# Rework of value-projection PSUM placement, PE/ACT/DVE ordering around the mixing step, and the closing sigmoid of the raw Bass recommender attention kernel

A Trainium2 kernel in raw Bass, reviewed for correctness before it was run.

## The reference

~~~python
import numpy as np
import jax
import jax.numpy as jnp
def _softmax(x, axis=-1):
    return jax.nn.softmax(x, axis=axis)
def _gelu(x):
    return jax.nn.gelu(x, approximate=True)
def _silu(x):
    return jax.nn.silu(x)
def _sigmoid(x):
    return jax.nn.sigmoid(x)
def _layernorm(x, axis=-1, eps=1e-05):
    m = jnp.mean(x, axis=axis, keepdims=True)
    v = jnp.var(x, axis=axis, keepdims=True)
    return (x - m) / jnp.sqrt(v + eps)
def _scatter_add(tgt, idx, src, axis=0):
    return tgt.at[idx].add(src)
def _segment_sum(src, seg, n):
    return jax.ops.segment_sum(src, seg, n)
kernel_name = 'mk_rec_standalone_d1_rec_r8_6722cf'
def setup_inputs(seed: int=0):
    np.random.seed(seed)
    _w = jnp.asarray
    def _rec_inputs():
        import jax
        import jax.numpy as jnp
        _rk = jax.random.key(seed)
        r_num_features = -0.00338568 + 1.0005 * jax.random.normal(jax.random.fold_in(_rk, 1), (2048, 13), jnp.float32)
        r_cat_features = jnp.stack([jax.random.randint(jax.random.fold_in(jax.random.fold_in(_rk, 2), 0), (2048,), 0, 1250, jnp.int32), jax.random.randint(jax.random.fold_in(jax.random.fold_in(_rk, 2), 1), (2048,), 0, 1250, jnp.int32), jax.random.randint(jax.random.fold_in(jax.random.fold_in(_rk, 2), 2), (2048,), 0, 1250, jnp.int32), jax.random.randint(jax.random.fold_in(jax.random.fold_in(_rk, 2), 3), (2048,), 0, 1250, jnp.int32), jax.random.randint(jax.random.fold_in(jax.random.fold_in(_rk, 2), 4), (2048,), 0, 1250, jnp.int32), jax.random.randint(jax.random.fold_in(jax.random.fold_in(_rk, 2), 5), (2048,), 0, 1250, jnp.int32), jax.random.randint(jax.random.fold_in(jax.random.fold_in(_rk, 2), 6), (2048,), 0, 1250, jnp.int32), jax.random.randint(jax.random.fold_in(jax.random.fold_in(_rk, 2), 7), (2048,), 0, 1250, jnp.int32), jax.random.randint(jax.random.fold_in(jax.random.fold_in(_rk, 2), 8), (2048,), 0, 1250, jnp.int32), jax.random.randint(jax.random.fold_in(jax.random.fold_in(_rk, 2), 9), (2048,), 1, 1250, jnp.int32), jax.random.randint(jax.random.fold_in(jax.random.fold_in(_rk, 2), 10), (2048,), 1, 9999, jnp.int32), jax.random.randint(jax.random.fold_in(jax.random.fold_in(_rk, 2), 11), (2048,), 0, 1250, jnp.int32), jax.random.randint(jax.random.fold_in(jax.random.fold_in(_rk, 2), 12), (2048,), 0, 1250, jnp.int32), jax.random.randint(jax.random.fold_in(jax.random.fold_in(_rk, 2), 13), (2048,), 0, 9999, jnp.int32), jax.random.randint(jax.random.fold_in(jax.random.fold_in(_rk, 2), 14), (2048,), 0, 1250, jnp.int32), jax.random.randint(jax.random.fold_in(jax.random.fold_in(_rk, 2), 15), (2048,), 0, 1250, jnp.int32), jax.random.randint(jax.random.fold_in(jax.random.fold_in(_rk, 2), 16), (2048,), 1, 1250, jnp.int32), jax.random.randint(jax.random.fold_in(jax.random.fold_in(_rk, 2), 17), (2048,), 0, 1250, jnp.int32), jax.random.randint(jax.random.fold_in(jax.random.fold_in(_rk, 2), 18), (2048,), 1, 1250, jnp.int32), jax.random.randint(jax.random.fold_in(jax.random.fold_in(_rk, 2), 19), (2048,), 0, 1250, jnp.int32), jax.random.randint(jax.random.fold_in(jax.random.fold_in(_rk, 2), 20), (2048,), 0, 1250, jnp.int32), jax.random.randint(jax.random.fold_in(jax.random.fold_in(_rk, 2), 21), (2048,), 1, 1250, jnp.int32), jax.random.randint(jax.random.fold_in(jax.random.fold_in(_rk, 2), 22), (2048,), 0, 1250, jnp.int32), jax.random.randint(jax.random.fold_in(jax.random.fold_in(_rk, 2), 23), (2048,), 1, 1250, jnp.int32), jax.random.randint(jax.random.fold_in(jax.random.fold_in(_rk, 2), 24), (2048,), 2, 1250, jnp.int32), jax.random.randint(jax.random.fold_in(jax.random.fold_in(_rk, 2), 25), (2048,), 1, 1250, jnp.int32)], axis=1)
        return (r_num_features, r_cat_features)
    r_num_features, r_cat_features = _rec_inputs()
    def _L0_rec_setup():
        import jax, jax.numpy as jnp
        import numpy as np
        B, NUM_NUM, NUM_CAT, VOCAB = (2048, 13, 26, 1250)
        E, L, H = (64, 3, 2)
        F = NUM_NUM + NUM_CAT
        D = E // H
        def _interact(x, wq, wk, wv, wo, wres):
            b, f, e = x.shape
            Q = (x @ wq.T).reshape(b, f, H, D)
            K = (x @ wk.T).reshape(b, f, H, D)
            V = (x @ wv.T).reshape(b, f, H, D)
            scores = jnp.einsum('bqhd,bkhd->bhqk', Q, K) / jnp.sqrt(jnp.float32(D))
            attn = jax.nn.softmax(scores, axis=-1)
            out = jnp.einsum('bhqk,bkhd->bqhd', attn, V).reshape(b, f, e)
            return out @ wo.T + x @ wres.T
        key = jax.random.key(seed)
        ks = jax.random.split(key, 12)
        s = 0.05
        return {'num_features': jax.random.normal(ks[0], (B, NUM_NUM), dtype=jnp.float32), 'cat_features': jax.random.randint(ks[1], (B, NUM_CAT), 0, VOCAB), 'W_num': jax.random.normal(ks[2], (NUM_NUM, E), dtype=jnp.float32) * s, 'b_num': jax.random.normal(ks[3], (NUM_NUM, E), dtype=jnp.float32) * s, 'cat_tables': jax.random.normal(ks[4], (NUM_CAT, VOCAB, E), dtype=jnp.float32) * s, 'W_Q': jax.random.normal(ks[5], (L, E, E), dtype=jnp.float32) * s, 'W_K': jax.random.normal(ks[6], (L, E, E), dtype=jnp.float32) * s, 'W_V': jax.random.normal(ks[7], (L, E, E), dtype=jnp.float32) * s, 'W_O': jax.random.normal(ks[8], (L, E, E), dtype=jnp.float32) * s, 'W_Res': jax.random.normal(ks[9], (L, E, E), dtype=jnp.float32) * s, 'W_final': jax.random.normal(ks[10], (1, F * E), dtype=jnp.float32) * s, 'b_final': jax.random.normal(ks[11], (1,), dtype=jnp.float32) * s}
    _L0_rec_all = _L0_rec_setup()
    _L0_rec_in = {k: v for k, v in _L0_rec_all.items() if k in ('W_num', 'b_num', 'cat_tables', 'W_Q', 'W_K', 'W_V', 'W_O', 'W_Res', 'W_final', 'b_final')}
    del _L0_rec_all
    return {'r_num_features': r_num_features, 'r_cat_features': r_cat_features, 'L0_rec_W_num': _L0_rec_in['W_num'], 'L0_rec_b_num': _L0_rec_in['b_num'], 'L0_rec_cat_tables': _L0_rec_in['cat_tables'], 'L0_rec_W_Q': _L0_rec_in['W_Q'], 'L0_rec_W_K': _L0_rec_in['W_K'], 'L0_rec_W_V': _L0_rec_in['W_V'], 'L0_rec_W_O': _L0_rec_in['W_O'], 'L0_rec_W_Res': _L0_rec_in['W_Res'], 'L0_rec_W_final': _L0_rec_in['W_final'], 'L0_rec_b_final': _L0_rec_in['b_final']}
def reference(r_num_features, r_cat_features, L0_rec_W_num, L0_rec_b_num, L0_rec_cat_tables, L0_rec_W_Q, L0_rec_W_K, L0_rec_W_V, L0_rec_W_O, L0_rec_W_Res, L0_rec_W_final, L0_rec_b_final):
    import jax
    import jax.numpy as jnp
    def _L0_rec_ref(num_features, cat_features, W_num, b_num, cat_tables, W_Q, W_K, W_V, W_O, W_Res, W_final, b_final):
        import jax, jax.numpy as jnp
        import numpy as np
        B, NUM_NUM, NUM_CAT, VOCAB = (2048, 13, 26, 1250)
        E, L, H = (64, 3, 2)
        F = NUM_NUM + NUM_CAT
        D = E // H
        def _interact(x, wq, wk, wv, wo, wres):
            b, f, e = x.shape
            Q = (x @ wq.T).reshape(b, f, H, D)
            K = (x @ wk.T).reshape(b, f, H, D)
            V = (x @ wv.T).reshape(b, f, H, D)
            scores = jnp.einsum('bqhd,bkhd->bhqk', Q, K) / jnp.sqrt(jnp.float32(D))
            attn = jax.nn.softmax(scores, axis=-1)
            out = jnp.einsum('bhqk,bkhd->bqhd', attn, V).reshape(b, f, e)
            return out @ wo.T + x @ wres.T
        num_emb = num_features[:, :, None] * W_num[None] + b_num[None]
        cat_emb = cat_tables[jnp.arange(NUM_CAT), cat_features]
        x = jnp.concatenate([num_emb, cat_emb], axis=1)
        for l in range(L):
            x = _interact(x, W_Q[l], W_K[l], W_V[l], W_O[l], W_Res[l])
        flat = x.reshape(x.shape[0], -1)
        logits = flat @ W_final.T + b_final
        return jax.nn.sigmoid(logits.squeeze(-1))
    y = _L0_rec_ref(r_num_features, r_cat_features, L0_rec_W_num, L0_rec_b_num, L0_rec_cat_tables, L0_rec_W_Q, L0_rec_W_K, L0_rec_W_V, L0_rec_W_O, L0_rec_W_Res, L0_rec_W_final, L0_rec_b_final)
    return y
_drawn_inputs = setup_inputs
def setup_inputs(seed=0):
    import zlib
    import numpy as np
    out = dict(_drawn_inputs(seed))
    spreads = {}
    factors = {'r_num_features': 8.0,
     'L0_rec_W_num': 8.0,
     'L0_rec_b_num': 8.0,
     'L0_rec_cat_tables': 8.0,
     'L0_rec_W_Q': 8.0,
     'L0_rec_W_K': 8.0,
     'L0_rec_W_V': 8.0,
     'L0_rec_W_O': 8.0,
     'L0_rec_W_Res': 8.0,
     'L0_rec_W_final': 8.0}
    for name, (base, spread) in spreads.items():
        noise = np.random.default_rng([zlib.crc32(name.encode()), seed]).standard_normal(out[name].shape)
        drawn = base * np.exp(spread * noise) if base else spread * noise
        out[name] = jnp.asarray(drawn.astype(out[name].dtype))
    for name, factor in factors.items():
        out[name] = (out[name] * factor).astype(out[name].dtype)
    return out
~~~

## The kernel before

This version failed with a data race:

~~~text
PsumBankConflict: PSUM bank conflict (core 0): PE WRITE(ps_val) and the earlier PE WRITE(ps_val) both use PSUM bank 1, partitions 0-31, and nothing orders them: the earlier instruction is PE instruction #21 and engine PE is only synchronized with PE instructions through #16. PSUM collision: two Tensor Engine matmuls from different row tiles (stationary operands at SBUF partitions 0 and 64, tiling mode 64x128) write the same PSUM bank quadrant (partitions 0-116 and 0-116) without ordering. The PE array runs different row tiles of one tiling mode concurrently; on trn2 this is NRT error 1004 (PSUM_COLLISION) at 4 or more fp32 columns per matmul and silently wrong sums at 1-2 columns. Order the two with a semaphore wait, or put them on different banks. (neuron-cc's scheduler fences such pairs, in a pass concourse does not run; Tile serializes the accesses to each PSUM bank.)
Prior Instruction I-269 :  PE Matmult wait:S[val_ready]>=R[PE_tmp_260] out=[dt.float32@ps_val_set:[[512, 117], [1, 128]]] in=[dt.float32@val_w_set:[[384, 64], [1, 128]], dt.float32@xt0_set:[[234, 64], [1, 117]]] start_tensor_calc=True stop_tensor_calc=True tile_size=(64, 128) tile_position=(0, 0) 
Current Instruction I-270 :  PE Matmult out=[dt.float32@ps_val_set+128:[[512, 117], [1, 128]]] in=[dt.float32@val_w_set+24576:[[384, 64], [1, 128]], dt.float32@xt0_set+14976:[[234, 64], [1, 117]]] start_tensor_calc=True stop_tensor_calc=True tile_size=(64, 128) tile_position=(64, 0) 
~~~

~~~python
from contextlib import ExitStack
import concourse.bass as bass
from concourse import mybir
F32 = mybir.dt.float32
I32 = mybir.dt.int32
U32 = mybir.dt.uint32
ALU = mybir.AluOpType
ACT = mybir.ActivationFunctionType
AX = mybir.AxisListType.X
B, NUM_NUM, NUM_CAT, VOCAB = 2048, 13, 26, 1250
E, L, H = 64, 3, 2
F = NUM_NUM + NUM_CAT
D = E // H
J = 3
T = 2
G = 2
TOK = J * F
CH = G * T * J
CHUNKS = -(-B // CH)
STEPS = CHUNKS + 1
NT = G * T
COLS = (CHUNKS + 2) * NT
CAT_ROWS = J * NUM_CAT
NUM_ROWS = J * NUM_NUM
P = 128
SCALE = float(D) ** -0.5
WINDOWS = ((0, 1), (2, 0), (1, 2))
W = len(WINDOWS)
def recsys_attention(nc, num, cat, cat_base, w_num, b_num, tables, wq, wk, wv, wo_t, wres_t, w_fin, b_fin, out):
    with ExitStack() as ctx:
        def sb(name, shape, dt=F32):
            return ctx.enter_context(nc.sbuf_tensor(name, shape, dt))
        def bank(name):
            return ctx.enter_context(nc.psum_tensor(name, [P, 512], F32))
        def sem(name):
            return ctx.enter_context(nc.semaphore(name))
        wq_sb = sb("wq_sb", [E, L, E])
        wk_sb = sb("wk_sb", [E, L, T, E])
        wv_sb = sb("wv_sb", [E, L, T, E])
        wo_sb = sb("wo_sb", [E, L, E])
        key_w = sb("key_w", [P, L, H, T, E])
        val_w = sb("val_w", [P, L, H, E])
        res_w = sb("res_w", [P, L, T, E])
        fin_w = sb("fin_w", [P, F])
        fin_b = sb("fin_b", [T, 1])
        neg_b = sb("neg_b", [T, 1])
        num_w = sb("num_w", [NUM_ROWS, E])
        num_b = sb("num_b", [NUM_ROWS, E])
        ident = sb("ident", [P, P])
        same = sb("same", [P, J])
        halves = sb("halves", [P, T])
        cat_sb = sb("cat_sb", [CAT_ROWS, COLS], I32)
        base_sb = sb("base_sb", [CAT_ROWS, 1], I32)
        cat_f = sb("cat_f", [CAT_ROWS, COLS])
        neg_f = sb("neg_f", [CAT_ROWS, COLS])
        base_f = sb("base_f", [CAT_ROWS, 1])
        row_sb = sb("row_sb", [CAT_ROWS, COLS], U32)
        num_sb = sb("num_sb", [NUM_ROWS, COLS])
        rows_now = sb("rows_now", [CAT_ROWS, NT], U32)
        tok_cat = sb("tok_cat", [CAT_ROWS, G, T, E])
        tok_num = sb("tok_num", [NUM_ROWS, G, T, E])
        tok_mul = sb("tok_mul", [NUM_ROWS, G, T, E])
        xt = [sb(f"xt{n}", [P, G, TOK]) for n in range(L)]
        keys = sb("keys", [P, G, J, H, F])
        vals = [sb(f"vals{n}", [TOK, G, T, H, E]) for n in range(L)]
        probs = sb("probs", [P, G, H, J, F])
        top = sb("top", [P, G, J, H])
        den = sb("den", [P, G, H, J])
        inv = sb("inv", [P, G, H, J])
        mix = sb("mix", [TOK, G * H * T, J, F])
        fin_x = sb("fin_x", [P, G, J, F])
        partial = sb("partial", [P, STEPS, G * J])
        ez = sb("ez", [T, STEPS * G * J])
        y = sb("y", [T, STEPS * G * J])
        ps_key, ps_val, ps_s, ps_t = bank("ps_key"), bank("ps_val"), bank("ps_s"), bank("ps_t")
        ps_y = [bank(f"ps_y{g}") for g in range(G)]
        ps_x, ps_w = bank("ps_x"), bank("ps_w")
        loaded = sem("loaded")
        small_loaded = sem("small_loaded")
        cat_loaded = sem("cat_loaded")
        zeroed = sem("zeroed")
        blank = sem("blank")
        const_made = sem("const_made")
        w_prod = sem("w_prod")
        w_kept = sem("w_kept")
        idx_step = sem("idx_step")
        W_LOADS, SMALL_LOADS = 6 + 2, 6
        with nc.Block() as block:
            @block.sync
            def _(sp):
                sp.dma_start(cat_sb[:], cat).then_inc(cat_loaded, 16)
                sp.dma_start(base_sb[:], cat_base).then_inc(cat_loaded, 16)
                sp.dma_start(wq_sb[:], wq.rearrange("l o i -> o l i")).then_inc(loaded, 16)
                sp.dma_start(wo_sb[:], wo_t.rearrange("l o i -> o l i")).then_inc(loaded, 16)
                for t in range(T):
                    sp.dma_start(wk_sb[:, :, t, :], wk.rearrange("l o i -> o l i")).then_inc(loaded, 16)
                    sp.dma_start(wv_sb[:, :, t, :], wv.rearrange("l o i -> o l i")).then_inc(loaded, 16)
                sp.wait_ge(zeroed, 1)
                for t in range(T):
                    sp.dma_start(res_w[E * t:E * (t + 1), :, t, :], wres_t.rearrange("l i o -> i l o")).then_inc(loaded, 16)
            @block.scalar
            def _(act):
                act.dma_start(num_sb[:], num).then_inc(small_loaded, 16)
                act.dma_start(num_w[:], w_num).then_inc(small_loaded, 16)
                act.dma_start(num_b[:], b_num).then_inc(small_loaded, 16)
                for t in range(T):
                    act.dma_start(fin_w[E * t:E * (t + 1), :], w_fin).then_inc(small_loaded, 16)
                act.dma_start(fin_b[:], b_fin).then_inc(small_loaded, 16)
                act.wait_ge(small_loaded, 16 * SMALL_LOADS)
                nc.scalar.mul(neg_b[:], fin_b[:], -1.0).then_inc(const_made, 1)
            @block.gpsimd
            def _(pool):
                nc.gpsimd.memset(res_w[:], 0.0).then_inc(zeroed, 1)
                nc.gpsimd.memset(ident[:], 0.0)
                nc.gpsimd.memset(same[:], 1.0).then_inc(blank, 1)
                pool.wait_ge(blank, 1)
                nc.gpsimd.affine_select(out=ident[:], in_=ident[:], compare_op=ALU.not_equal, fill=1.0, base=0,
                                        pattern=[[-1, P]], channel_multiplier=1)
                nc.gpsimd.affine_select(out=same[:], in_=same[:], compare_op=ALU.is_ge, fill=0.0, base=0,
                                        pattern=[[-F, J]], channel_multiplier=1).then_inc(blank, 1)
                pool.wait_ge(blank, 2)
                nc.gpsimd.affine_select(out=same[:], in_=same[:], compare_op=ALU.is_ge, fill=0.0, base=F - 1,
                                        pattern=[[F, J]], channel_multiplier=-1).then_inc(const_made, 1)
            @block.vector
            def _(dve):
                for x in (*xt, *vals, probs, mix, partial, key_w, halves):
                    nc.vector.memset(x[:], 0.0 if x is not probs else 1.0)
                for x in (ps_s, ps_t, *ps_y):
                    nc.vector.memset(x[:], 0.0)
                nc.vector.memset(keys[:], 0.0).then_inc(w_kept, 1)
                dve.wait_ge(w_kept, 1)
                for t in range(T):
                    nc.vector.memset(halves[E * t:E * (t + 1), t:t + 1], 1.0)
                dve.wait_ge(cat_loaded, 32)
                nc.vector.tensor_copy(base_f[:], base_sb[:])
                nc.vector.tensor_copy(cat_f[:], cat_sb[:]).then_inc(idx_step, 1)
                dve.wait_ge(idx_step, 1)
                nc.vector.tensor_scalar(neg_f[:], cat_f[:], 0.0, float(VOCAB), ALU.is_lt, ALU.mult).then_inc(idx_step, 1)
                dve.wait_ge(idx_step, 2)
                nc.vector.tensor_tensor(neg_f[:], cat_f[:], neg_f[:], ALU.add).then_inc(idx_step, 1)
                dve.wait_ge(idx_step, 3)
                nc.vector.tensor_scalar(cat_f[:], neg_f[:], 0.0, float(VOCAB - 1), ALU.max, ALU.min).then_inc(idx_step, 1)
                dve.wait_ge(idx_step, 4)
                nc.vector.tensor_scalar(row_sb[:], cat_f[:], base_f[:, 0:1], None, ALU.add).then_inc(idx_step, 1)
                for n in range(L):
                    for h in range(H):
                        dve.wait_ge(w_prod, n * H + h + 1)
                        for t in range(T):
                            half = slice(E * t, E * (t + 1))
                            nc.vector.tensor_copy(key_w[half, n, h, t, :], ps_w[half, 0:E])
                        nc.vector.tensor_copy(val_w[:, n, h, :], ps_w[:, E:2 * E]).then_inc(w_kept, 1)
            @block.tensor
            def _(pe):
                pe.wait_ge(loaded, 16 * W_LOADS)
                for n in range(L):
                    for h in range(H):
                        pe.wait_ge(w_kept, 1 + n * H + h)
                        rows = slice(D * h, D * (h + 1))
                        nc.tensor.matmul(ps_w[:, 0:E], wk_sb[rows, n, :, :].rearrange("o t i -> o (t i)"), wq_sb[rows, n, :],
                                         start=True, stop=True)
                        nc.tensor.matmul(ps_w[:, E:2 * E], wv_sb[rows, n, :, :].rearrange("o t i -> o (t i)"), wo_sb[rows, n, :],
                                         start=True, stop=True).then_inc(w_prod, 1)
        rows_set = sem("rows_set")
        mul_done = sem("mul_done")
        gathered = [sem(f"gathered{n}") for n in range(NT)]
        num_ready = sem("num_ready")
        x_turned = sem("x_turned")
        x_ready = sem("x_ready")
        key_done = sem("key_done")
        key_ready = sem("key_ready")
        val_done = sem("val_done")
        val_ready = sem("val_ready")
        s_done = sem("s_done")
        top_ready = sem("top_ready")
        sub_ready = sem("sub_ready")
        exp_ready = sem("exp_ready")
        den_ready = sem("den_ready")
        inv_ready = sem("inv_ready")
        p_ready = sem("p_ready")
        t_done = sem("t_done")
        mix_act = sem("mix_act")
        mix_dve = sem("mix_dve")
        y_done = [sem(f"y_done{g}") for g in range(G)]
        y_used = [sem(f"y_used{g}") for g in range(G)]
        fin_done = sem("fin_done")
        primed = sem("primed")
        tab_rows = tables.rearrange("c v e -> (c v) e")
        probs_r = probs[:].rearrange("p g h j k -> p g j h k")
        mix_t = ps_t[0:TOK, :].rearrange("p (n q) -> p n q", q=E)
        with nc.Block() as block:
            @block.gpsimd
            def _(pool):
                def fetch(i):
                    nc.gpsimd.tensor_copy(rows_now[:], row_sb[:, bass.ds(i * NT, NT)]).then_inc(rows_set, 1)
                    nc.gpsimd.tensor_tensor(
                        tok_mul[:].rearrange("p g t e -> p (g t) e"),
                        num_w[:].unsqueeze(1).to_broadcast([NUM_ROWS, NT, E]),
                        num_sb[:, bass.ds(i * NT, NT)].unsqueeze(2).to_broadcast([NUM_ROWS, NT, E]),
                        ALU.mult).then_inc(mul_done, 1)
                    pool.wait_ge(mul_done, i + 1)
                    nc.gpsimd.tensor_tensor(
                        tok_num[:].rearrange("p g t e -> p (g t) e"), tok_mul[:].rearrange("p g t e -> p (g t) e"),
                        num_b[:].unsqueeze(1).to_broadcast([NUM_ROWS, NT, E]), ALU.add).then_inc(num_ready, 1)
                    pool.wait_ge(rows_set, i + 1)
                    for n in range(NT):
                        pool.indirect_dma_start(
                            out=tok_cat[:, n // T, n % T, :], out_offset=None, in_=tab_rows,
                            in_offset=bass.IndirectOffsetOnAxis(ap=rows_now[:, n:n + 1], axis=0),
                        ).then_inc(gathered[n], 16)
                fetch(0)
                with pool.Fori(0, STEPS) as i:
                    pool.wait_ge(x_turned, i + 1)
                    fetch(i + 1)
                for n in range(NT):
                    pool.wait_ge(gathered[n], 16 * (STEPS + 1))
            @block.tensor
            def _(pe):
                def turn(i):
                    for n in range(NT):
                        pe.wait_ge(gathered[n], 16 * (i + 1))
                    pe.wait_ge(num_ready, i + 1)
                    for g in range(G):
                        nc.tensor.transpose(ps_x[:, g * TOK:g * TOK + CAT_ROWS],
                                            tok_cat[:, g, :, :].rearrange("p t e -> p (t e)"), ident[0:CAT_ROWS, 0:CAT_ROWS])
                        last = nc.tensor.transpose(ps_x[:, g * TOK + CAT_ROWS:(g + 1) * TOK],
                                                   tok_num[:, g, :, :].rearrange("p t e -> p (t e)"), ident[0:NUM_ROWS, 0:NUM_ROWS])
                    last.then_inc(x_turned, 1)
                turn(0)
                with pe.Fori(0, STEPS) as i:
                    for w, (front, back) in enumerate(WINDOWS):
                        n = i * W + w
                        if front == 0:
                            pe.wait_ge(x_ready, i + 1)
                        for g in range(G):
                            pe.wait_ge(y_used[g], n + 1)
                            for h in range(H):
                                last = nc.tensor.matmul(ps_key[:, (h * G + g) * TOK:(h * G + g + 1) * TOK],
                                                        key_w[:, front, h, :, :].rearrange("p t e -> p (t e)"), xt[front][:, g, :],
                                                        start=True, stop=True, skip_group_check=True)
                        last.then_inc(key_done, 1)
                        pe.wait_ge(val_ready, n + 1)
                        for g in range(G):
                            for t in range(T):
                                half = slice(E * t, E * (t + 1))
                                c = (g * T + t) * H * E
                                last = nc.tensor.matmul(ps_val[0:TOK, c:c + H * E], xt[front][half, g, :],
                                                        val_w[half, front, :, :].rearrange("p h e -> p (h e)"),
                                                        start=True, stop=True, skip_group_check=True)
                        last.then_inc(val_done, 1)
                        pe.wait_ge(p_ready, n + 1)
                        for g in range(G):
                            for h in range(H):
                                c = (g * H + h) * P
                                last = nc.tensor.transpose(ps_t[0:TOK, c:c + P],
                                                           probs[:, g, h, :, :].rearrange("p j k -> p (j k)"), ident[:])
                        last.then_inc(t_done, 1)
                        pe.wait_ge(key_ready, n + 1)
                        pe.wait_ge(sub_ready, n + 1)
                        for g in range(G):
                            for j in range(J):
                                for t in range(T):
                                    half = slice(E * t, E * (t + 1))
                                    c = (g * J + j) * H * F
                                    last = nc.tensor.matmul(ps_s[E * t:E * t + F, c:c + H * F],
                                                            xt[front][half, g, j * F:(j + 1) * F],
                                                            keys[half, g, j, :, :].rearrange("p h k -> p (h k)"),
                                                            start=True, stop=True, skip_group_check=True)
                        last.then_inc(s_done, 1)
                        for g in range(G):
                            nc.tensor.matmul(ps_y[g][:, 0:TOK], res_w[:, back, :, :].rearrange("p t e -> p (t e)"),
                                             xt[back][:, g, :], start=True, stop=False, skip_group_check=True)
                            if g == 0:
                                pe.wait_ge(mix_act, n + 1)
                                pe.wait_ge(mix_dve, n + 1)
                            for t in range(T):
                                for h in range(H):
                                    last = nc.tensor.matmul(ps_y[g][E * t:E * (t + 1), 0:TOK], vals[back][:, g, t, h, :],
                                                            mix[:, (g * H + h) * T + t, :, :].rearrange("p j q -> p (j q)"),
                                                            start=False, stop=(h == H - 1), skip_group_check=True)
                            last.then_inc(y_done[g], 1)
                        if w == W - 1:
                            turn(i + 1)
            @block.scalar
            def _(act):
                def take_x(i):
                    act.wait_ge(x_turned, i + 1)
                    nc.scalar.activation(xt[0][:].rearrange("p g (j f) -> p g j f", j=J),
                                         ps_x[:, 0:G * TOK].rearrange("p (g f j) -> p g j f", g=G, j=J),
                                         ACT.Copy).then_inc(x_ready, 1)
                def take_y(g, n, back):
                    act.wait_ge(y_done[g], n + 1)
                    nc.scalar.activation(xt[back + 1][:, g, :], ps_y[g][:, 0:TOK], ACT.Copy).then_inc(y_used[g], 1)
                for s in (val_ready, exp_ready):
                    act.sem_inc(s, 1)
                take_x(0)
                with act.Fori(0, STEPS) as i:
                    for w, (front, back) in enumerate(WINDOWS):
                        n = i * W + w
                        act.wait_ge(key_done, n + 1)
                        nc.scalar.activation(keys[:].rearrange("p g j h k -> p h (g j) k"),
                                             ps_key[:, 0:H * G * TOK].rearrange("p (h n k) -> p h n k", h=H, k=F),
                                             ACT.Copy).then_inc(key_ready, 1)
                        act.wait_ge(val_done, n + 1)
                        nc.scalar.activation(vals[front][:].rearrange("p g t h e -> p (g t h e)"), ps_val[0:TOK, :],
                                             ACT.Copy).then_inc(val_ready, 1)
                        act.wait_ge(t_done, n + 1)
                        for j in range(J - 1):
                            last = nc.scalar.activation(mix[:, :, j, :], mix_t[:, :, 0:F], ACT.Copy,
                                                        scale=same[0:TOK, j:j + 1])
                        last.then_inc(mix_act, 1)
                        if back < L - 1:
                            take_y(0, n, back)
                        act.wait_ge(sub_ready, n + 2)
                        nc.scalar.activation(probs[:], probs[:], ACT.Exp, scale=SCALE).then_inc(exp_ready, 1)
                        if back < L - 1:
                            take_y(1, n, back)
                        if w == W - 1:
                            take_x(i + 1)
            @block.vector
            def _(dve):
                for s in (sub_ready, *y_used):
                    dve.sem_inc(s, 1)
                with dve.Fori(0, STEPS) as i:
                    for w, (front, back) in enumerate(WINDOWS):
                        n = i * W + w
                        dve.wait_ge(exp_ready, n + 1)
                        nc.vector.tensor_reduce(den[:], probs[:], AX, ALU.add).then_inc(den_ready, 1)
                        dve.wait_ge(den_ready, n + 1)
                        nc.vector.reciprocal(inv[:], den[:]).then_inc(inv_ready, 1)
                        dve.wait_ge(inv_ready, n + 1)
                        nc.vector.tensor_tensor(probs[:].rearrange("p g h j k -> p (g h j) k"),
                                                probs[:].rearrange("p g h j k -> p (g h j) k"),
                                                inv[:].rearrange("p g h j -> p (g h j)").unsqueeze(2).to_broadcast([P, G * H * J, F]),
                                                ALU.mult).then_inc(p_ready, 1)
                        dve.wait_ge(t_done, n + 1)
                        nc.vector.tensor_scalar(mix[:, :, J - 1, :], mix_t[:, :, 0:F], same[0:TOK, J - 1:J], None,
                                                ALU.mult).then_inc(mix_dve, 1)
                        dve.wait_ge(s_done, n + 1)
                        scores = ps_s[:, 0:G * J * H * F].rearrange("p (r k) -> p r k", k=F)
                        nc.vector.tensor_reduce(top[:].rearrange("p g j h -> p (g j h)"), scores, AX, ALU.max).then_inc(top_ready, 1)
                        dve.wait_ge(top_ready, n + 1)
                        for g in range(G):
                            last = nc.vector.tensor_tensor(
                                probs_r[:, g], ps_s[:, g * J * H * F:(g + 1) * J * H * F].rearrange("p (j h k) -> p j h k", j=J, h=H),
                                top[:, g].unsqueeze(3).to_broadcast([P, J, H, F]), ALU.subtract)
                        last.then_inc(sub_ready, 1)
                        if back == L - 1:
                            for g in range(G):
                                dve.wait_ge(y_done[g], n + 1)
                                nc.vector.tensor_tensor(fin_x[:, g], ps_y[g][:, 0:TOK].rearrange("p (j f) -> p j f", j=J),
                                                        fin_w[:].unsqueeze(1).to_broadcast([P, J, F]), ALU.mult).then_inc(y_used[g], 1)
                            for g in range(G):
                                dve.wait_ge(y_used[g], n + 2)
                            nc.vector.tensor_reduce(partial[:, bass.ds(i, 1), :].rearrange("p s c -> p (s c)"),
                                                    fin_x[:].rearrange("p g j f -> p (g j) f"), AX, ALU.add).then_inc(fin_done, 1)
        z_done = sem("z_done")
        e_done = sem("e_done")
        y_step = sem("y_step")
        written = sem("written")
        NZ = STEPS * G * J
        cuts = [(a, min(512, NZ - a)) for a in range(0, NZ, 512)]
        banks = [ps_key, ps_val, ps_s]
        with nc.Block() as block:
            @block.tensor
            def _(pe):
                pe.wait_ge(fin_done, STEPS)
                flat = partial[:].rearrange("p s c -> p (s c)")
                for b, (a, m) in enumerate(cuts):
                    last = nc.tensor.matmul(banks[b][0:T, 0:m], halves[:], flat[:, a:a + m], start=True, stop=True)
                last.then_inc(z_done, 1)
            @block.scalar
            def _(act):
                act.wait_ge(z_done, 1)
                for b, (a, m) in enumerate(cuts):
                    last = nc.scalar.activation(ez[:, a:a + m], banks[b][0:T, 0:m], ACT.Exp, bias=neg_b[:, 0:1], scale=-1.0)
                last.then_inc(e_done, 1)
            @block.vector
            def _(dve):
                dve.wait_ge(e_done, 1)
                nc.vector.tensor_scalar(ez[:], ez[:], 1.0, None, ALU.add).then_inc(y_step, 1)
                dve.wait_ge(y_step, 1)
                nc.vector.reciprocal(y[:], ez[:]).then_inc(y_step, 1)
            @block.sync
            def _(sp):
                sp.wait_ge(y_step, 2)
                sp.dma_start(out, y[:]).then_inc(written, 16)
                sp.wait_ge(written, 16)
def kernel(**inputs):
    import numpy as np
    import concourse.bacc as bacc
    from concourse.bass_utils import run_bass_kernel_spmd as run
    a = {k.removeprefix("L0_rec_"): np.asarray(v) for k, v in inputs.items()}
    order = np.minimum(np.arange(COLS * J), B - 1)
    def by_triple(x):
        return np.ascontiguousarray(x[order].reshape(COLS, J, -1).transpose(2, 1, 0).reshape(-1, COLS))
    fin = a["W_final"].reshape(F, E)
    laid = {
        "num": by_triple(a["r_num_features"]),
        "cat": by_triple(a["r_cat_features"]),
        "cat_base": np.repeat(np.arange(NUM_CAT, dtype=np.int32) * VOCAB, J)[:, None],
        "w_num": np.repeat(a["W_num"], J, axis=0),
        "b_num": np.repeat(a["b_num"], J, axis=0),
        "tables": a["cat_tables"],
        "wq": a["W_Q"],
        "wk": a["W_K"],
        "wv": a["W_V"],
        "wo_t": a["W_O"].transpose(0, 2, 1),
        "wres_t": a["W_Res"].transpose(0, 2, 1),
        "w_fin": np.concatenate([fin[NUM_NUM:], fin[:NUM_NUM]]).T,
        "b_fin": np.repeat(a["b_final"][None], T, axis=0),
    }
    nc = bacc.Bacc("TRN2", target_bir_lowering=False, num_devices=1)
    arrays, args = {}, []
    for name, x in laid.items():
        x = np.ascontiguousarray(x)
        arrays[f"in_{name}"] = x
        args.append(nc.dram_tensor(f"in_{name}", x.shape, mybir.dt.from_np(x.dtype), kind="ExternalInput").ap())
    args.append(nc.dram_tensor("out_y", (T, STEPS * G * J), F32, kind="ExternalOutput").ap())
    recsys_attention(nc, *args)
    r = run(nc, [arrays], core_ids=[0])
    got = np.asarray(r.results[0]["out_y"]).reshape(T, STEPS, G, J)[:, 1:]
    return np.ascontiguousarray(got.transpose(1, 2, 0, 3).reshape(-1)[:B])
~~~

## The change

The value projections of the two sample halves run on different row tiles of the PE array, so each half now gets its own PSUM bank, paid for by letting weight preparation borrow `ps_key` instead of a dedicated bank. DVE now starts its share of the mix after ACT has finished reading the same transposed-probability bank. The first residual projection is issued ahead of the score matmuls to keep PE busy while the mix is prepared. The closing sigmoid is rebuilt from exp(-|z|) so that large logits cannot overflow.

~~~diff
--- before.py
+++ after.py
@@ -42,9 +42,8 @@
         val_w = sb("val_w", [P, L, H, E])
         res_w = sb("res_w", [P, L, T, E])
         fin_w = sb("fin_w", [P, F])
         fin_b = sb("fin_b", [T, 1])
-        neg_b = sb("neg_b", [T, 1])
         num_w = sb("num_w", [NUM_ROWS, E])
         num_b = sb("num_b", [NUM_ROWS, E])
         ident = sb("ident", [P, P])
         same = sb("same", [P, J])
@@ -69,13 +68,16 @@
         inv = sb("inv", [P, G, H, J])
         mix = sb("mix", [TOK, G * H * T, J, F])
         fin_x = sb("fin_x", [P, G, J, F])
         partial = sb("partial", [P, STEPS, G * J])
+        z = sb("z", [T, STEPS * G * J])
+        size = sb("size", [T, STEPS * G * J])
         ez = sb("ez", [T, STEPS * G * J])
         y = sb("y", [T, STEPS * G * J])
-        ps_key, ps_val, ps_s, ps_t = bank("ps_key"), bank("ps_val"), bank("ps_s"), bank("ps_t")
+        ps_key, ps_s, ps_t = bank("ps_key"), bank("ps_s"), bank("ps_t")
+        ps_val = ctx.enter_context(nc.psum_tensor("ps_val", [P, T, 512], F32))
         ps_y = [bank(f"ps_y{g}") for g in range(G)]
-        ps_x, ps_w = bank("ps_x"), bank("ps_w")
+        ps_x = bank("ps_x")
         loaded = sem("loaded")
         small_loaded = sem("small_loaded")
         cat_loaded = sem("cat_loaded")
         zeroed = sem("zeroed")
@@ -106,9 +108,8 @@
                 for t in range(T):
                     act.dma_start(fin_w[E * t:E * (t + 1), :], w_fin).then_inc(small_loaded, 16)
                 act.dma_start(fin_b[:], b_fin).then_inc(small_loaded, 16)
                 act.wait_ge(small_loaded, 16 * SMALL_LOADS)
-                nc.scalar.mul(neg_b[:], fin_b[:], -1.0).then_inc(const_made, 1)
             @block.gpsimd
             def _(pool):
                 nc.gpsimd.memset(res_w[:], 0.0).then_inc(zeroed, 1)
                 nc.gpsimd.memset(ident[:], 0.0)
@@ -146,20 +147,20 @@
                     for h in range(H):
                         dve.wait_ge(w_prod, n * H + h + 1)
                         for t in range(T):
                             half = slice(E * t, E * (t + 1))
-                            nc.vector.tensor_copy(key_w[half, n, h, t, :], ps_w[half, 0:E])
-                        nc.vector.tensor_copy(val_w[:, n, h, :], ps_w[:, E:2 * E]).then_inc(w_kept, 1)
+                            nc.vector.tensor_copy(key_w[half, n, h, t, :], ps_key[half, 0:E])
+                        nc.vector.tensor_copy(val_w[:, n, h, :], ps_key[:, E:2 * E]).then_inc(w_kept, 1)
             @block.tensor
             def _(pe):
                 pe.wait_ge(loaded, 16 * W_LOADS)
                 for n in range(L):
                     for h in range(H):
                         pe.wait_ge(w_kept, 1 + n * H + h)
                         rows = slice(D * h, D * (h + 1))
-                        nc.tensor.matmul(ps_w[:, 0:E], wk_sb[rows, n, :, :].rearrange("o t i -> o (t i)"), wq_sb[rows, n, :],
+                        nc.tensor.matmul(ps_key[:, 0:E], wk_sb[rows, n, :, :].rearrange("o t i -> o (t i)"), wq_sb[rows, n, :],
                                          start=True, stop=True)
-                        nc.tensor.matmul(ps_w[:, E:2 * E], wv_sb[rows, n, :, :].rearrange("o t i -> o (t i)"), wo_sb[rows, n, :],
+                        nc.tensor.matmul(ps_key[:, E:2 * E], wv_sb[rows, n, :, :].rearrange("o t i -> o (t i)"), wo_sb[rows, n, :],
                                          start=True, stop=True).then_inc(w_prod, 1)
         rows_set = sem("rows_set")
         mul_done = sem("mul_done")
         gathered = [sem(f"gathered{n}") for n in range(NT)]
@@ -196,13 +197,13 @@
                         tok_mul[:].rearrange("p g t e -> p (g t) e"),
                         num_w[:].unsqueeze(1).to_broadcast([NUM_ROWS, NT, E]),
                         num_sb[:, bass.ds(i * NT, NT)].unsqueeze(2).to_broadcast([NUM_ROWS, NT, E]),
                         ALU.mult).then_inc(mul_done, 1)
+                    pool.wait_ge(rows_set, i + 1)
                     pool.wait_ge(mul_done, i + 1)
                     nc.gpsimd.tensor_tensor(
                         tok_num[:].rearrange("p g t e -> p (g t) e"), tok_mul[:].rearrange("p g t e -> p (g t) e"),
                         num_b[:].unsqueeze(1).to_broadcast([NUM_ROWS, NT, E]), ALU.add).then_inc(num_ready, 1)
-                    pool.wait_ge(rows_set, i + 1)
                     for n in range(NT):
                         pool.indirect_dma_start(
                             out=tok_cat[:, n // T, n % T, :], out_offset=None, in_=tab_rows,
                             in_offset=bass.IndirectOffsetOnAxis(ap=rows_now[:, n:n + 1], axis=0),
@@ -241,10 +242,10 @@
                         pe.wait_ge(val_ready, n + 1)
                         for g in range(G):
                             for t in range(T):
                                 half = slice(E * t, E * (t + 1))
-                                c = (g * T + t) * H * E
-                                last = nc.tensor.matmul(ps_val[0:TOK, c:c + H * E], xt[front][half, g, :],
+                                c = g * H * E
+                                last = nc.tensor.matmul(ps_val[0:TOK, t, c:c + H * E], xt[front][half, g, :],
                                                         val_w[half, front, :, :].rearrange("p h e -> p (h e)"),
                                                         start=True, stop=True, skip_group_check=True)
                         last.then_inc(val_done, 1)
                         pe.wait_ge(p_ready, n + 1)
@@ -253,10 +254,14 @@
                                 c = (g * H + h) * P
                                 last = nc.tensor.transpose(ps_t[0:TOK, c:c + P],
                                                            probs[:, g, h, :, :].rearrange("p j k -> p (j k)"), ident[:])
                         last.then_inc(t_done, 1)
+                        def project(g):
+                            nc.tensor.matmul(ps_y[g][:, 0:TOK], res_w[:, back, :, :].rearrange("p t e -> p (t e)"),
+                                             xt[back][:, g, :], start=True, stop=False, skip_group_check=True)
                         pe.wait_ge(key_ready, n + 1)
                         pe.wait_ge(sub_ready, n + 1)
+                        project(0)
                         for g in range(G):
                             for j in range(J):
                                 for t in range(T):
                                     half = slice(E * t, E * (t + 1))
@@ -266,13 +271,13 @@
                                                             keys[half, g, j, :, :].rearrange("p h k -> p (h k)"),
                                                             start=True, stop=True, skip_group_check=True)
                         last.then_inc(s_done, 1)
                         for g in range(G):
-                            nc.tensor.matmul(ps_y[g][:, 0:TOK], res_w[:, back, :, :].rearrange("p t e -> p (t e)"),
-                                             xt[back][:, g, :], start=True, stop=False, skip_group_check=True)
                             if g == 0:
                                 pe.wait_ge(mix_act, n + 1)
                                 pe.wait_ge(mix_dve, n + 1)
+                            else:
+                                project(g)
                             for t in range(T):
                                 for h in range(H):
                                     last = nc.tensor.matmul(ps_y[g][E * t:E * (t + 1), 0:TOK], vals[back][:, g, t, h, :],
                                                             mix[:, (g * H + h) * T + t, :, :].rearrange("p j q -> p (j q)"),
@@ -300,9 +305,10 @@
                         nc.scalar.activation(keys[:].rearrange("p g j h k -> p h (g j) k"),
                                              ps_key[:, 0:H * G * TOK].rearrange("p (h n k) -> p h n k", h=H, k=F),
                                              ACT.Copy).then_inc(key_ready, 1)
                         act.wait_ge(val_done, n + 1)
-                        nc.scalar.activation(vals[front][:].rearrange("p g t h e -> p (g t h e)"), ps_val[0:TOK, :],
+                        nc.scalar.activation(vals[front][:].rearrange("p g t h e -> p t g (h e)"),
+                                             ps_val[0:TOK, :, 0:G * H * E].rearrange("p t (g x) -> p t g x", g=G),
                                              ACT.Copy).then_inc(val_ready, 1)
                         act.wait_ge(t_done, n + 1)
                         for j in range(J - 1):
                             last = nc.scalar.activation(mix[:, :, j, :], mix_t[:, :, 0:F], ACT.Copy,
@@ -331,9 +337,9 @@
                         nc.vector.tensor_tensor(probs[:].rearrange("p g h j k -> p (g h j) k"),
                                                 probs[:].rearrange("p g h j k -> p (g h j) k"),
                                                 inv[:].rearrange("p g h j -> p (g h j)").unsqueeze(2).to_broadcast([P, G * H * J, F]),
                                                 ALU.mult).then_inc(p_ready, 1)
-                        dve.wait_ge(t_done, n + 1)
+                        dve.wait_ge(mix_act, n + 1)
                         nc.vector.tensor_scalar(mix[:, :, J - 1, :], mix_t[:, :, 0:F], same[0:TOK, J - 1:J], None,
                                                 ALU.mult).then_inc(mix_dve, 1)
                         dve.wait_ge(s_done, n + 1)
                         scores = ps_s[:, 0:G * J * H * F].rearrange("p (r k) -> p r k", k=F)
@@ -358,32 +364,40 @@
         y_step = sem("y_step")
         written = sem("written")
         NZ = STEPS * G * J
         cuts = [(a, min(512, NZ - a)) for a in range(0, NZ, 512)]
-        banks = [ps_key, ps_val, ps_s]
+        banks = [ps_key, ps_t, ps_s]
         with nc.Block() as block:
             @block.tensor
             def _(pe):
                 pe.wait_ge(fin_done, STEPS)
                 flat = partial[:].rearrange("p s c -> p (s c)")
                 for b, (a, m) in enumerate(cuts):
                     last = nc.tensor.matmul(banks[b][0:T, 0:m], halves[:], flat[:, a:a + m], start=True, stop=True)
                 last.then_inc(z_done, 1)
+            @block.vector
+            def _(dve):
+                dve.wait_ge(z_done, 1)
+                for b, (a, m) in enumerate(cuts):
+                    last = nc.vector.tensor_scalar(z[:, a:a + m], banks[b][0:T, 0:m], fin_b[:, 0:1], None, ALU.add)
+                last.then_inc(y_step, 1)
+                dve.wait_ge(y_step, 1)
+                nc.vector.scalar_tensor_tensor(out=size[:], in0=z[:], scalar=-1.0, in1=z[:], op0=ALU.mult, op1=ALU.max).then_inc(y_step, 1)
+                dve.wait_ge(e_done, 1)
+                nc.vector.tensor_scalar(y[:], ez[:], 1.0, None, ALU.add).then_inc(y_step, 1)
+                nc.vector.scalar_tensor_tensor(out=z[:], in0=z[:], scalar=0.0, in1=ez[:], op0=ALU.is_ge,
+                                               op1=ALU.max).then_inc(y_step, 1)
+                dve.wait_ge(y_step, 4)
+                nc.vector.reciprocal(size[:], y[:]).then_inc(y_step, 1)
+                dve.wait_ge(y_step, 5)
+                nc.vector.tensor_tensor(y[:], z[:], size[:], ALU.mult).then_inc(y_step, 1)
             @block.scalar
             def _(act):
-                act.wait_ge(z_done, 1)
-                for b, (a, m) in enumerate(cuts):
-                    last = nc.scalar.activation(ez[:, a:a + m], banks[b][0:T, 0:m], ACT.Exp, bias=neg_b[:, 0:1], scale=-1.0)
-                last.then_inc(e_done, 1)
-            @block.vector
-            def _(dve):
-                dve.wait_ge(e_done, 1)
-                nc.vector.tensor_scalar(ez[:], ez[:], 1.0, None, ALU.add).then_inc(y_step, 1)
-                dve.wait_ge(y_step, 1)
-                nc.vector.reciprocal(y[:], ez[:]).then_inc(y_step, 1)
+                act.wait_ge(y_step, 2)
+                nc.scalar.activation(ez[:], size[:], ACT.Exp, scale=-1.0).then_inc(e_done, 1)
             @block.sync
             def _(sp):
-                sp.wait_ge(y_step, 2)
+                sp.wait_ge(y_step, 6)
                 sp.dma_start(out, y[:]).then_inc(written, 16)
                 sp.wait_ge(written, 16)
 def kernel(**inputs):
     import numpy as np
~~~

## The check

The check is the build for the chip, then a run in the instruction-level simulator with its race detector on. The run must end, and the outputs must be finite and agree with the reference within bounds. The ways it can end:

A. it passes
B. a data race: two accesses to the same memory (SBUF, PSUM or DRAM) that nothing orders, a PSUM bank conflict among them
C. a semaphore race: a wait that different increments can meet, or an increment or clear that is not ordered with a wait and can change what the wait sees
D. deadlock or hang: instructions wait on each other for ever, whether the build finds the cycle, the simulator stops, or the run times out
E. NaN or inf turns up in an output or on the way
F. wrong values: finite, but they differ from the reference by more than the check allows
G. a read of memory that was never written or still holds another tile's data, or an access out of bounds
H. the build refuses the kernel: no space, an operand or instruction that the hardware rules do not allow, or a check of the builder such as low-precision accumulation
I. the chip stops the program with an error

## The review, before the run

**PSUM budget.** `ps_key`, `ps_s`, `ps_t`, `ps_y0`, `ps_y1` and `ps_x` take one bank each and `ps_val` [P, 2, 512] takes two. That is exactly 8. Every matmul output stays inside one bank; the largest `ps_val` slice is columns 128..255 of bank t.

**Row tiles (the earlier failure).**
- The value matmuls use stationary rows 0 or 64 and write `ps_val[0:TOK, t, c:c + H * E]`. Row tile 0 only touches bank 0 and row tile 64 only bank 1; g=0 and g=1 of one t share a row tile.
- Score matmuls also use two row tiles in one bank, but write partitions 0-38 and 64-102, which are different quadrants.
- The `ps_y` matmuls (K=128 and K=117) all start at row 0.
- Weight preparation uses rows 0 and 32 in `ps_key`, separated by `pe.wait_ge(w_kept, 1 + n * H + h)`. The block boundary separates it from the main loop.

**ACT against DVE on `ps_t`.** The Trainium skill's PSUM page says two engines reading one bank and quadrant together collide. `dve.wait_ge(mix_act, n + 1)` puts DVE after both ACT reads. It also carries `t_done` transitively, so DVE's later overwrite of `probs` and `mix` remains ordered after PE's reads. PE waits for `mix_act` and `mix_dve` before it can reach the next transposes.

**Other banks.**
- `ps_key` is rewritten after `key_ready`, `ps_val` after `val_ready`, `ps_s` after `sub_ready`, and `ps_x` after `x_ready`.
- The early `project(0)` writes `ps_y[0]`, already covered by `pe.wait_ge(y_used[g], n + 1)`. The matmuls between it and its accumulation go to `ps_s`, so its written bits survive. `project` is called in the same trip, so `back` is current.

**Counts.** At window n, `val_ready`, `exp_ready`, `sub_ready` and `y_used` each hold 1 + n from the presets and earlier windows, matching the n+1 waits. `y_used` comes from ACT in windows 0 and 1 and from DVE in window 2, each gated by `y_done`, so no increment can run early. `gathered` gets 173 fetches, matching 16 * (STEPS + 1). The last fetch reads columns 688..691 of 692.

**Deadlock.** DVE's mix now needs ACT's mix, which needs `key_done`, `val_done` and `t_done`. Of these, PE issues `t_done` after `p_ready`, which DVE has already given. PE's score matmuls need no mix. ACT's exp needs `sub_ready`, which needs `s_done` and ACT's own earlier `mix_act`. There is no cycle, including across `turn(i + 1)`.

**Value copy layout.** The output view "p t g (h e)" and the input "p t (g x)" are both [117, 2, 2, 128]. `vals[back][:, g, t, h, :]` still receives its own slice. The two-bank ACT read is permitted by the skill.

**Prologue.** `neg_b` is gone, but ACT still waits for all six small loads before the barrier. On Pool, `rows_set` is still waited for before the gathers. Unwritten score rows 39-63 and 103-127 were zeroed, so softmax stays finite there.

**Closing block.** NZ is 1032, giving three cuts in three banks. `y_step` runs 1 (z), 2 (|z|), 3 (1+ez), 4 (numerator), 5 (reciprocal), 6 (product). The waits at 1, 2, 4, 5 and 6 match, and `e_done` orders reuse of `z` and `size`. For z ≥ 0 the numerator is max(1, ez) = 1; otherwise it is ez. This is the sigmoid with no overflow.

**Numerics, the place least trusted.** With every weight scaled by 8, later-layer scores are very large, softmax is nearly a hard choice, and logits are far beyond sigmoid's transition. The kernel premultiplies Wq with Wk and Wv with Wo, which changes rounding against the reference. A near-tie could change one token's choice and, rarely, push a logit across zero. All arithmetic is fp32 and the maximum is subtracted before scaling, so only rare rows are exposed. The rest of the loop lies past the earlier failure point, which leaves some risk of an ordering fault not seen here.

A 75%, B 7%, C 1%, D 2%, E 1%, F 9%, G 1%, H 3%, I 1%.

Forecast: A

## The result

The version passed the check.

## Why

**Value projections.** The earlier version stopped on two writes to `ps_val`, from stationary rows 0 and 64, in one bank and on partitions 0-116. The new tensor is `[P, T, 512]`, and one step of `t` is 512 fp32, which is one bank.

The output `ps_val[0:TOK, t, c:c + H * E]` therefore sends row tile 0 to one bank and row tile 64 to the other. Columns run from `c = g * H * E`, so 0..255 of each bank are used. The two `g` writes inside a bank share a row tile. Had `t` stayed in the column offset, both row tiles would have met in one bank again, and the earlier report shows how that ends.

The ACT copy follows the new layout. Its output view "p t g (h e)" and input view "p t g x" both have shape [117, 2, 2, 128]. A swapped `t` and `g` would keep the shape, since both are 2, and would give wrong values (not run).

**Eight banks.** Two banks for `ps_val` and six single ones fill PSUM. This works because weight preparation now borrows `ps_key`. Inside the prologue, `w_prod` and `w_kept` alternate PE and DVE. The first key matmul of the main loop has no `key_ready` wait ahead of it, so the end of the first `nc.Block()` separates it from DVE's last `ps_key` read.

**`ps_t` readers.** `dve.wait_ge(mix_act, n + 1)` starts the DVE read after both ACT reads. `mix_act` rises once per window, on the last of two in-order activations, so n + 1 is the right count. ACT reached them through `t_done`, so DVE keeps that ordering too. PE waits for `mix_act` and `mix_dve` before its next transposes. With the old `t_done` wait the two engines could read the bank together; the earlier run stopped before showing whether the detector objects.

**Early `project(0)`.** `pe.wait_ge(y_used[g], n + 1)` precedes it in every window, so `ps_y[0]` is free. The same wait makes `xt[back]` current where `back` is 1 or 2; where `back` is 0, `xt[0]` comes from `take_x` and is covered by the `x_ready` wait of window 0 in the same trip. Only `ps_s` matmuls run between it and its accumulation, so nothing clears the written bits of `ps_y[0]`. A `start=True` matmul into other columns of the same quadrants of that bank in between would have made the next accumulating matmul there overwrite the residual (not run).

**Closing sigmoid.** Since `size` is |z|, the exact `exp(-size)` is at most 1 and cannot overflow. For z ≥ 0 the numerator is max(1, ez) = 1; otherwise it is max(0, ez) = ez. Dividing by 1 + ez gives the sigmoid on both sides. The old `exp(-z)` overflows fp32 once z falls below about -88.7, and every float input except `b_final` is scaled by 8. Whether any logit went that far is not shown.

`y_step` counts 1 for z, 2 for |z|, 3 for 1 + ez, 4 for the numerator, 5 for the reciprocal and 6 for the product. The waits at 1, 2, 4, 5 and 6 match these. A store still waiting for 2 could have sent `y` out before it was final (not run).

**Not settled.** Only the `ps_val` fault was seen before the change. Whether the `mix_act` wait, the moved `rows_set` wait or the new sigmoid were needed to pass is not shown. The distance between the outputs and the bounds is not shown either.

## On a chip

The Trainium skill's page "ScalarE: Activation LUTs" measures `exp` off by up to 165 ULP on trn2 for inputs in [1,2) and gives up to 187 ULP computed from the tables over [-10,10], and no run above shows how much room the bounds leave for that through three softmax layers. The semaphore order between engines is in the code, so the PSUM orderings should carry over, but no chip run is shown.

## The review in hindsight

The forecast was right. The deciding step was the row-tile check: "Row tile 0 only touches bank 0 and row tile 64 only bank 1; g=0 and g=1 of one t share a row tile." It answered the earlier report directly. The review then made the same check on the score, residual and weight-preparation matmuls.

Its treatment of `mix_act` was complete as well: it noted that the wait replaces `t_done` without losing the order against PE.

The nine percent for wrong values rested on near-ties in a nearly hard softmax. That was a general worry without a computed margin, and the run does not show whether it was close. A smaller gap concerns `project(0)`: the review argued that its PSUM bank was free but did not say which waits make the operand `xt[back]` current, namely `y_used` where `back` is 1 or 2 and `x_ready` where it is 0.

## What to carry to other kernels

When matmuls of one tiling mode use different row tiles, list the bank and 32-partition quadrants each one writes, and where two row tiles meet in the same bank and quadrant, give each its own bank or quadrants or order the writes. The score matmuls here passed the simulator with two row tiles in different quadrants of one bank, and no chip run is shown for that. Two engines that only read the same quadrant of one PSUM bank also need an order between them, by the Trainium skill's page "PSUM — Partial Sum Buffer". When a wait is replaced by a later semaphore, check that the new one still carries the old one's order and rises once for each trip that waits on it. When a bank is borrowed for setup, find what separates the last setup read from the first write of the main loop.
